# A change to a kernel

A Trainium2 kernel in raw Bass. Each change is traced through the code before it is run; then its result is given, and at the end why.

## The inputs

From the reference program:

~~~python
kernel_name = 'mk_prb_d1_jaxref_r4_e87aea'
_drawn_inputs = setup_inputs
def setup_inputs(seed: int=0):
    np.random.seed(seed)
    _w = jnp.asarray
    def _L0_attn_setup():
        import jax, jax.numpy as jnp
        import numpy as np
        B, S, D = (2, 512, 256)
        H = 16
        DK = 256
        DV = 256
        EPS = 1e-05
        key = jax.random.key(seed)
        k1, k2, k3, k4 = jax.random.split(key, 4)
        x = jax.random.normal(k1, (B, S, D), dtype=jnp.float32)
        Wq = jax.random.normal(k2, (DK, D), dtype=jnp.float32) * 0.02
        Wk = jax.random.normal(k3, (DK, D), dtype=jnp.float32) * 0.02
        Wv = jax.random.normal(k4, (DV, D), dtype=jnp.float32) * 0.02
        return {'x': x, 'Wq': Wq, 'Wk': Wk, 'Wv': Wv}
    _L0_attn_in = _L0_attn_setup()
    def _L0_ffn_setup():
        import jax, jax.numpy as jnp
        import numpy as np
        D_MODEL = 256
        HIDDEN = 1024
        NUM_EXPERTS = 8
        TOP_K = 2
        key = jax.random.key(seed)
        k_x, k_g, k_in, k_out = jax.random.split(key, 4)
        bound_in = 1.0 / HIDDEN
        bound_out = 1.0 / D_MODEL
        x = jax.random.normal(k_x, (2, 512, D_MODEL), dtype=jnp.float32)
        w_gate = jax.random.uniform(k_g, (NUM_EXPERTS, D_MODEL), dtype=jnp.float32, minval=-D_MODEL ** (-0.5), maxval=D_MODEL ** (-0.5))
        w_in = jax.random.uniform(k_in, (NUM_EXPERTS, HIDDEN, D_MODEL), dtype=jnp.float32, minval=-bound_in, maxval=bound_in)
        w_out = jax.random.uniform(k_out, (NUM_EXPERTS, D_MODEL, HIDDEN), dtype=jnp.float32, minval=-bound_out, maxval=bound_out)
        return {'x': x, 'w_gate': w_gate, 'w_in': w_in, 'w_out': w_out}
    _L0_ffn_in = _L0_ffn_setup()
    _d = {'L0_attn_x': _L0_attn_in['x'], 'L0_attn_Wq': _L0_attn_in['Wq'], 'L0_attn_Wk': _L0_attn_in['Wk'], 'L0_attn_Wv': _L0_attn_in['Wv'], 'L0_ffn_w_gate': _L0_ffn_in['w_gate'], 'L0_ffn_w_in': _L0_ffn_in['w_in'], 'L0_ffn_w_out': _L0_ffn_in['w_out']}
    _x0 = _d['L0_attn_x']
    _d['L0_attn_x'] = jax.random.normal(jax.random.fold_in(jax.random.key(seed), 1), (4, 1024, 256), dtype=_x0.dtype)
    del _x0
    return _d
def setup_inputs(seed=0):
    import zlib
    import numpy as np
    out = dict(_drawn_inputs(seed))
    spreads = {}
    factors = {'L0_attn_Wq': 8.0,
     'L0_attn_Wk': 8.0,
     'L0_attn_Wv': 8.0,
     'L0_ffn_w_gate': 22.411,
     'L0_ffn_w_in': 8.0,
     'L0_ffn_w_out': 8.0}
    for name, (base, spread) in spreads.items():
        noise = np.random.default_rng([zlib.crc32(name.encode()), seed]).standard_normal(out[name].shape)
        drawn = base * np.exp(spread * noise) if base else spread * noise
        out[name] = jnp.asarray(drawn.astype(out[name].dtype))
    for name, factor in factors.items():
        out[name] = (out[name] * factor).astype(out[name].dtype)
    return out
~~~

## The kernel

This version passes the check below. Parts that the changes do not touch are left out, as marked.

~~~python
import concourse.bass as bass
from concourse import mybir
from contextlib import ExitStack
FP32 = mybir.dt.float32
FP32R = mybir.dt.float32r
BF16 = mybir.dt.bfloat16
ALU = mybir.AluOpType
ACT = mybir.ActivationFunctionType
AX = mybir.AxisListType
P = 128
EPS = 1e-5
BIG = 3e38
def attention_and_experts(nc, x, wq_t, wk_t, wv_t, wg_t, w_in, w_out_t, out):
    BATCH, S, D = x.shape
    T = BATCH * S
    NT = T // P
    KT = D // P
    HEADS = 16
    DH = D // HEADS
    NB = HEADS * BATCH
    TB = T // NB
    G = D // DH
    POS = TB * G
    NKT = POS // P
    HALF = POS // 2
    TC = 4
    CH = TC * P
    NC = T // CH
    BC = CH // TB
# ... lines 30 to 39 stand in the diff
    EARLY = BATCH - 1
    Y1 = NT - NKT
# ... lines 42 to 52 stand in the diff
            return ctx.enter_context(nc.sbuf_tensor(name, shape, dt))
        def sem(name, n=None):
            if n is None:
                return ctx.enter_context(nc.semaphore(name))
            return [ctx.enter_context(nc.semaphore(f"{name}{i}")) for i in range(n)]
        acc = sb("acc", [P, NT, D])
        xn = sb("xn", [P, NT, D])
# ... lines 60 to 66 left out
        onesm = sb("onesm", [P, P])
        xnc = sb("xnc", [P, 2, TC, D])
        xth = sb("xth", [P, 2, KT, CH], FP32R)
# ... lines 70 to 73 left out
        part = sb("part", [P, 4, TC])
# ... lines 75 to 80 left out
        zero = sb("zero", [P, 8])
        spare = sb("spare", [P, 2, TC, D])
# ... lines 83 to 93 left out
        first = sb("first", [P, NT])
# ... lines 95 to 102 left out
        wp = sb("wp", [P, 4, POS])
        win = [wp[:, 2 * s, :].rearrange("p (h d) -> p h d", h=HU) for s in range(2)]
# ... lines 105 to 122 stand in the diff
        ystat = sb("ystat", [P, NT, 6])
        bmv = sb("bmv", [P, BATCH, 2])
        dev2 = sb("dev2", [P, BATCH])
        bmean = sb("bmean", [P, BATCH, 2])
# ... lines 127 to 129 left out
        ps = ctx.enter_context(nc.psum_tensor("ps", [P, 8, 512], FP32))
        XT_BANK = (0, 1)
        QK_BANK = (2, 3, 2, 3)
# ... lines 133 to 142 stand in the diff
        stats_done = sem("stats_done")
        part_done = sem("part_done")
# ... lines 145 to 154 left out
        xt_stored = sem("xt_stored", 2)
# ... lines 156 to 158 left out
        v_ready = sem("v_ready", 2)
# ... lines 160 to 164 left out
        gap_done = sem("gap_done")
        gexp_done = sem("gexp_done")
# ... lines 167 to 176 stand in the diff
        mh_done = sem("mh_done")
        ml_done = sem("ml_done")
        xtt_in = sem("xtt_in", XS)
        y_ready = sem("y_ready", E // 2)
        ff_added = sem("ff_added", E // 2)
        ff_sum = sem("ff_sum")
        att_const = sem("att_const")
# ... lines 184 to 201 stand in the diff
        fin_pe = sem("fin_pe")
        fin_pool = sem("fin_pool")
        zd_done = sem("zd_done")
# ... lines 205 to 217 stand in the diff
                       v_d[bass.ds(n * TB, TB), o, :])
        block = ctx.enter_context(nc.Block())
        @block.sync
        def _(sp):
# ... lines 222 to 224 left out
            def load_weights(e, s):
# ... lines 226 to 229 left out
                rows = bass.ds(e * HID + s * HU * P, HU * P)
# ... lines 231 to 257 left out
            for h in range(2):
                load_weights(E - 1, h)
            for p in range(2):
                sp.wait_ge(xt_stored[p], 32 * NC // 2)
# ... lines 262 to 310 stand in the diff
                sp.wait_ge(o_done, i + 1)
                sp.dma_start(out_v[:, TC * c + t:TC * c + t + n, :], outs[p][:, t:t + n]).then_inc(o_out[p], 16)
            for p in range(4):
                sp.wait_ge(o_out[p], 16 * sum(slot == p for _, slot, _, _ in pieces))
        @block.gpsimd
        def _(pool):
# ... lines 317 to 325 left out
            with pool.Fori(0, NC // 2) as k:
                for p in range(2):
                    c = 2 * k + p
                    pool.wait_ge(mv_done, 2 * (c + 1))
                    nc.gpsimd.tensor_tensor(veps[:], var[:], epst[:, 0:TC], ALU.add).then_inc(veps_done, 1)
                    pool.wait_ge(veps_done, c + 1)
                    nc.gpsimd.tensor_tensor(rstd[:], veps[:], mhalf[:, 0:TC], ALU.pow).then_inc(rstd_done, 1)
                    pool.wait_ge(xn_done, TC * (c + 1))
# ... lines 334 to 379 stand in the diff
                                        mhalf[:, 0:entries.stop - entries.start], ALU.pow).then_inc(fin_pool, 1)
            batch_rstd(0, slice(0, EARLY))
            residual(NB // 2 - 1)
            batch_rstd(1, slice(EARLY, BATCH))
        @block.scalar
        def _(act):
# ... lines 386 to 444 left out
                    chunk(2 * k + p, (k + p, 1 - p))
            chunk(NC - 2, (NC // 2 - 1, 1))
# ... lines 447 to 453 stand in the diff
                                  [:, :, bass.ds(c * CH + b * TB, TB)]).then_inc(dq_in[p], 16)
# ... lines 455 to 470 stand in the diff
            for p in range(2):
                act.wait_ge(xn_saved[p], NC // 2)
            act.wait_ge(ml_done, KT * E)
# ... lines 474 to 478 left out
                split_qk(2 * k + 1, 1, k)
# ... lines 480 to 510 stand in the diff
                first_tile = EARLY * TPB + TC * p
                for h in range(2):
                    t = slice(h * TC // 2, (h + 1) * TC // 2)
                    nc.scalar.activation(xnc[:, p, t], xn[:, first_tile + t.start:first_tile + t.stop, :], ACT.Identity,
                                         bias=bshift[:, EARLY:BATCH], scale=brstd[:, EARLY:BATCH]).then_inc(z_done, 1)
# ... lines 516 to 522 stand in the diff
                for t in range(TC):
                    nc.vector.bn_stats(st[:, t, :], acc[:, bass.ds(TC * c + t, 1), :].rearrange("p o d -> p (o d)")
# ... lines 525 to 605 left out
            def add_experts(t, banks):
                tile = acc[:, bass.ds(t, 1), :].rearrange("p o d -> p (o d)")
                for j in banks:
                    dve.wait_ge(y_ready[j], t + 1)
                    for h, total in enumerate((tile, odd[:])):
# ... lines 611 to 617 left out
                        else:
                            nc.vector.scalar_tensor_tensor(out=total, in0=product, scalar=gate, in1=total,
                                                           op0=ALU.mult, op1=ALU.add).then_inc(ff_added[j], 1)
                if banks[-1] == E // 2 - 1:
                    dve.wait_ge(ff_added[-1], 2 * t + 2)
# ... lines 623 to 683 stand in the diff
                    last_aggr = nc.vector.bn_aggr(bmv[:, b, :], ystat[:, b * TPB:(b + 1) * TPB, :].rearrange("p t s -> p (t s)"))
                last_aggr.then_inc(fin_d, 1)
# ... lines 686 to 692 stand in the diff
                                        ALU.subtract).then_inc(fin_d, 1)
                dve.wait_ge(fin_d, 7 * part + 3)
                nc.vector.tensor_tensor(dev2[:, entries], dev2[:, entries], dev2[:, entries], ALU.mult).then_inc(fin_d, 1)
# ... lines 696 to 702 stand in the diff
                nc.vector.scalar_tensor_tensor(out=bshift[:, entries], in0=bmean[:, entries, 0], scalar=-1.0,
# ... lines 704 to 712 stand in the diff
            dve.wait_ge(ff_sum, NT)
            dve.wait_ge(fin_d, 7)
            for c in range(EARLY * NC // BATCH):
# ... lines 716 to 718 left out
                nc.vector.tensor_scalar(xnc[:, p], xn[:, TC * c:TC * (c + 1), :], brstd[:, b:b + 1], bshift[:, b:b + 1],
                                        ALU.mult, ALU.add).then_inc(zd_done, 1)
                dve.wait_ge(zd_done, c + 1)
# ... lines 722 to 728 stand in the diff
            deviations(1, late)
            variances(1, late)
# ... lines 731 to 740 left out
        def _(pe):
            def transposes(c, k, p):
                pe.wait_ge(xn_done, TC * (c + 1))
                pe.wait_ge(xtl_done, KT * c)
                for kt in range(KT):
                    for t in range(TC):
                        last = nc.tensor.transpose(ps[:, XT_BANK[kt], t * P:(t + 1) * P],
                                                   xnc[:, p, t, kt * P:(kt + 1) * P], ident[:])
                    last.then_inc(xt_psum[p], 1)
            def project_qk(c, p):
                pe.wait_ge(xtl_done, KT * (c + 1))
                for o in range(4):
                    pe.wait_ge(qk_evac, 4 * c + o - 1 if o > 1 else 4 * c)
                    products = [(w, v, kt) for w, v in ((wqkh, xth), (wqkh, xtl), (wqkl, xth)) for kt in range(KT)]
                    for i, (w, v, kt) in enumerate(products):
                        last = nc.tensor.matmul(ps[:, QK_BANK[o], :], w[:, o // 2, kt, (o % 2) * P:(o % 2 + 1) * P],
                                                v[:, p, kt, :], start=i == 0, stop=i == len(products) - 1)
                    last.then_inc(qk_ready, 1)
            def project_v(c, p, t):
# ... lines 760 to 763 left out
                for i, (x_t, w, kt) in enumerate(products):
                    last = nc.tensor.matmul(ps[:, bank, 0:D + E], x_t[:, p, kt, t * P:(t + 1) * P], w[:, kt, :],
                                            start=i == 0, stop=i == len(products) - 1)
                last.then_inc(v_ready[t % 2], 1)
            def expert_product(e, s):
# ... lines 769 to 771 left out
                for dh in range(KT):
                    for h in range(HU):
                        last = nc.tensor.matmul(ps[:, M_BANK[dh], 0:D], win[s][:, h, dh * P:(dh + 1) * P],
# ... lines 775 to 801 left out
            def y_bank(t, slot, j):
                pe.wait_ge(ff_added[j], 2 * t)
                products = [(v, m, kt) for kt in range(KT) for v, m in ((xtth, mth), (xtth, mtl), (xttl, mth))]
                for i, (v, m, kt) in enumerate(products):
                    last = nc.tensor.matmul(ps[:, Y_BANK[j], :], v[:, slot, kt, :],
# ... lines 807 to 810 left out
            for h in range(2):
                pe.wait_ge(v_evac[h], 2 * NC)
                pe.wait_ge(lg_evac[h], 2 * NC)
            with pe.Fori(0, Y1 // XS) as k:
                for slot in range(XS):
# ... lines 816 to 888 stand in the diff
                for qt in range(NKT):
                    t = Y1 + NKT // 2 * n + qt // 2
                    if qt % 2 == 0:
# ... lines 892 to 910 stand in the diff
def build(nc, arrays, out_shape):
    args = [nc.dram_tensor(name, a.shape, mybir.dt.from_np(a.dtype), kind="ExternalInput").ap()
# ... lines 913 to 935 left out
~~~

## The check

Each version is built for the chip and then run in the instruction-level simulator with its race detector on. The run must end, and the outputs must be finite and agree with the reference within bounds. A version can fail by a data race, a semaphore race, a deadlock, NaN or inf, wrong values, a read of memory that it has not written, or a refusal by the build. The simulator fills memory that was never written with NaN and refuses most reads of bytes that still belong to an earlier tile.

## Change 1, to the kernel above

~~~diff
--- before.py
+++ after.py
@@ -30,10 +30,10 @@
     E, HID, _ = w_in.shape
     HU = HID // 2 // P
     VW = DH + 1
-    TERMS_Q = (0, 1, 2, 0, 1, 0)
-    TERMS_K = (0, 0, 0, 1, 1, 2)
-    FR = DH * len(TERMS_Q)
-    SR = FR + 3
+    TERMS = 3
+    FR = DH * TERMS
+    SR = FR + 2
+    ROWS = P // 2
     SLOTS = 4
     TPB = NT // BATCH
     XS = 4
@@ -42,11 +42,11 @@
     x_v = x.rearrange("a (t p) d -> p (a t) d", p=P)
     out_v = out.rearrange("a (t p) d -> p (a t) d", p=P)
     qk_d = nc.dram_tensor("qk_d", [2, KT * P, T], FP32, kind="Internal").ap()
-    third_d = nc.dram_tensor("third_d", [2, 3, NB * DH, POS], BF16, kind="Internal").ap()
+    feat_d = nc.dram_tensor("feat_d", [2, 2, NB * DH, POS], FP32, kind="Internal").ap()
     xth_d = nc.dram_tensor("xth_d", [KT, P, T], FP32, kind="Internal").ap()
     xtl_d = nc.dram_tensor("xtl_d", [KT, P, T], FP32, kind="Internal").ap()
     v_d = nc.dram_tensor("v_d", [T, 2, NKT * VW], FP32, kind="Internal").ap()
-    max_d = nc.dram_tensor("max_d", [2, P, 32], BF16, kind="Internal").ap()
+    max_d = nc.dram_tensor("max_d", [2, P, 32], FP32, kind="Internal").ap()
     ctx = ExitStack()
     with ctx:
         def sb(name, shape, dt=FP32):
@@ -105,18 +105,16 @@
         wout = [wp[:, 2 * s + 1, :].rearrange("p (h d) -> p h d", h=HU) for s in range(2)]
         dqk = [stage[:].rearrange("p k t -> p (k t)"), xnc[:].rearrange("p f t d -> p (f t d)")]
         dq = [[a[:, f * POS:(f + 1) * POS] for f in range(2)] for a in dqk]
-        room = [wp[:, i, :] for i in range(4)] + [spare[:, i].rearrange("p t d -> p (t d)") for i in range(2)]
-        room = [r.bitcast(BF16)[:, h * POS:(h + 1) * POS] for r in room for h in range(2)]
-        third = [[room[6 * p + 3 * f:6 * p + 3 * f + 3] for f in range(2)] for p in range(2)]
+        hi = [[wp[:, 2 * p + f, :].bitcast(FP32R) for f in range(2)] for p in range(2)]
         outs = [spare[:, i] for i in range(2)]
         outs += [stage[:, 2 * i:2 * i + 2].rearrange("p k (t d) -> p (k t) d", d=D) for i in range(2)]
-        qf = sb("qf", [SR, SLOTS, POS], BF16)
-        kf = sb("kf", [SR, SLOTS, POS], BF16)
+        qf = sb("qf", [P, SLOTS, POS], FP32R)
+        kf = xth[:].rearrange("p a k t -> p (a k) t")
         vb = sb("vb", [P, 2, NKT, VW])
         negm = sb("negm", [P, 2, NKT])
-        mrest = sb("mrest", [P, 2, NKT])
-        mpart = sb("mpart", [P, 2, 32], BF16)
-        mt32 = sb("mt32", [P, 2, 32], BF16)
+        mhi = sb("mhi", [P, 2, NKT], FP32R)
+        mpart = sb("mpart", [P, 2, 32])
+        mt32 = sb("mt32", [P, 2, 32])
         ot = sb("ot", [P, 4, 2, TB])
         rden = sb("rden", [P, 4, 4])
         att = sb("att", [P, D])
@@ -133,10 +131,10 @@
         V_BANK = (5, 6)
         M_BANK = (4, 7)
         MAX_BANK = (0, 2)
-        ST_BANK = (4, 5)
+        ST_BANK = (4, 5, 7)
         Y_BANK = (4, 5, 6, 7)
         PV_BANK = 6
-        TR_BANK = 7
+        MEAN_BANK = (1, 3)
         w_small = sem("w_small")
         x_in = sem("x_in", 2)
         const_step = sem("const_step")
@@ -167,10 +165,8 @@
         gates_done = sem("gates_done")
         dq_in = sem("dq_in", 2)
         hi_done = sem("hi_done", 2)
-        r1_done = sem("r1_done", 2)
-        mid_done = sem("mid_done", 2)
         lo_done = sem("lo_done", 2)
-        third_out = sem("third_out", 4)
+        feat_out = sem("feat_out", 4)
         w_in_s = sem("w_in_s", 2)
         first_half = sem("first_half")
         m_ready = sem("m_ready")
@@ -184,18 +180,16 @@
         feat_in = sem("feat_in", SLOTS)
         vb_in = sem("vb_in", 2)
         st_ready = sem("st_ready", 2)
-        exp_done = sem("exp_done", 2)
-        pv_done = sem("pv_done", 4)
+        exp_done = sem("exp_done")
+        pv_done = sem("pv_done")
         pv_evac = sem("pv_evac")
-        max_ready = sem("max_ready", 2)
-        max_done = sem("max_done", 2)
+        turn_ready = sem("turn_ready")
+        turn_done = sem("turn_done")
         msplit = sem("msplit")
         mt_done = sem("mt_done")
         mrow_out = sem("mrow_out", 2)
         mrow_in = sem("mrow_in", SLOTS)
-        tr_done = sem("tr_done")
         rden_done = sem("rden_done")
-        norm_done = sem("norm_done")
         y_done = sem("y_done")
         ystat_done = sem("ystat_done")
         fin_d = sem("fin_d")
@@ -205,13 +199,29 @@
         z_done = sem("z_done")
         o_done = sem("o_done")
         o_out = sem("o_out", 4)
+        max_turn, row_turn = {}, {}
+        def next_turn():
+            return len(max_turn) + len(row_turn)
+        for n in range(2):
+            for qt in range(NKT):
+                max_turn[n, qt] = next_turn()
+        for n in range(NB):
+            for qt in range(NKT):
+                if n + 2 < NB:
+                    max_turn[n + 2, qt] = next_turn()
+                if qt == 4 and n % 2 == 0 and n > 0:
+                    row_turn[n // 2 - 1] = next_turn()
+        row_turn[NB // 2 - 1] = next_turn()
         def feature_loads(n):
             block_rows = bass.ds(n * DH, DH)
-            for first_row, terms in ((0, 3), (3, 2), (5, 1)):
-                rows = slice(first_row * DH, (first_row + terms) * DH)
-                yield qf, rows, third_d[0, 0:terms, block_rows, :]
-                yield kf, rows, third_d[1, first_row // 2 if terms < 3 else 0, block_rows, :
-                                        ].unsqueeze(0).to_broadcast([terms, DH, POS])
+            for half in range(2):
+                first = half * ROWS
+                keys = slice(half * HALF, (half + 1) * HALF)
+                yield (qf, slice(first, first + 2 * DH), slice(0, POS),
+                       feat_d[0, 0, block_rows, :].unsqueeze(0).to_broadcast([2, DH, POS]))
+                yield qf, slice(first + 2 * DH, first + FR), slice(0, POS), feat_d[0, 1, block_rows, :]
+                yield kf, slice(first, first + 2 * DH), slice(0, HALF), feat_d[1, 0:2, block_rows, keys]
+                yield kf, slice(first + 2 * DH, first + FR), slice(0, HALF), feat_d[1, 0, block_rows, keys]
         def value_loads(n, par):
             for o in range(2):
                 yield (vb[o * TB:(o + 1) * TB, par].rearrange("p k v -> p (k v)"),
@@ -262,49 +272,48 @@
             with sp.Fori(1, Y1 // XS) as k:
                 for slot in range(XS):
                     next_xt(XS * k + slot, slot)
-            def features(n, slot):
-                for dst, rows, source in feature_loads(n):
-                    sp.dma_start(dst[rows, slot, :], source).then_inc(feat_in[slot], 16)
-            def values(n, par):
+            def features(n):
+                slot = n % SLOTS
+                for dst, rows, columns, source in feature_loads(n):
+                    sp.dma_start(dst[rows, slot, columns].bitcast(FP32), source).then_inc(feat_in[slot], 16)
+            def values(n):
+                par = n % 2
                 for dst, source in value_loads(n, par):
                     sp.dma_start(dst, source).then_inc(vb_in[par], 16)
-            def max_rows(slot, par, nth, gen_in, gen_slot):
-                sp.wait_ge(mt_done, nth + 1)
-                sp.wait_ge(mrow_in[(slot + 2) % SLOTS], 16 * gen_in)
+            def max_rows(n):
+                slot, par = n % SLOTS, n % 2
+                sp.wait_ge(mt_done, n + 1)
+                if n >= 2:
+                    before = n - 2
+                    sp.wait_ge(mrow_in[before % SLOTS], 32 * (before // SLOTS + 1))
                 sp.dma_start(max_d[par], mt32[:, par]).then_inc(mrow_out[par], 16)
-                sp.wait_ge(mrow_out[par], 16 * (gen_slot + 1))
-                for c in range(3):
-                    sp.dma_start(qf[FR + c:FR + c + 1, slot, :].rearrange("o (t q r) -> o t q r", q=4, r=32),
-                                 max_d[par].rearrange("(q c t) r -> c t q r", q=4, c=4)[c:c + 1]
+                sp.wait_ge(mrow_out[par], 16 * (n // 2 + 1))
+                for half in range(2):
+                    first = half * ROWS + FR
+                    sp.dma_start(qf[first:first + 2, slot, :].bitcast(FP32).rearrange("c (t q r) -> c t q r", q=4, r=32),
+                                 max_d[par].rearrange("(q c t) r -> c t q r", q=4, c=4)[0:2]
                                  ).then_inc(mrow_in[slot], 16)
+            sp.wait_ge(att_const, 2)
             for f in range(2):
-                sp.wait_ge(third_out[f], 48)
+                sp.wait_ge(feat_out[f], 32)
             for t in range(Y1, NT):
                 if t - Y1 < SLOTS:
-                    features(t - Y1, t - Y1)
+                    features(t - Y1)
                 next_xt(t, t % XS)
             sp.wait_ge(v_stored, 16 * NC)
-            values(0, 0)
-            max_rows(0, 0, 0, 0, 0)
-            for s in third_out:
-                sp.wait_ge(s, 48 * NC // 2)
-            def step(i, u):
-                n = SLOTS * i + u
-                sp.wait_ge(pv_done[3], 2 * n)
-                values(n + 1, (u + 1) % 2)
-                m = u + 1
-                max_rows(m % SLOTS, m % 2, n + 1, 3 * (i if u == 0 else i + (m - 2) // SLOTS + 1),
-                         2 * i + m // 2)
-            def step_features(i, u):
-                for h in range(2):
-                    sp.wait_ge(st_ready[h], NKT * (SLOTS * i + u + 1))
-                features(SLOTS * i + u + SLOTS, u)
-            with sp.Fori(0, NB // SLOTS - 1) as i:
-                for u in range(SLOTS):
-                    step(i, u)
-                    step_features(i, u)
-            for u in range(SLOTS - 1):
-                step(NB // SLOTS - 1, u)
+            values(0)
+            max_rows(0)
+            for s in feat_out:
+                sp.wait_ge(s, 32 * NC // 2)
+            for n in range(NB - 1):
+                if n:
+                    sp.wait_ge(pv_done, NKT * n)
+                values(n + 1)
+                max_rows(n + 1)
+                if n + SLOTS < NB:
+                    for half in range(2):
+                        sp.wait_ge(st_ready[half], NKT * (n + 1))
+                    features(n + SLOTS)
             pieces = [(c, c % 4, 0, TC) for c in range(EARLY * NC // BATCH)]
             pieces += [(c, c % 4, h * TC // 2, TC // 2) for c in range(EARLY * NC // BATCH, NC) for h in range(2)]
             for i, (c, p, t, n) in enumerate(pieces):
@@ -334,46 +343,39 @@
                     nc.gpsimd.tensor_tensor(xn[:, bass.ds(TC * c, TC), :], xnc[:, p],
                                             zero[:, 0:TC].unsqueeze(2).to_broadcast([P, TC, D]),
                                             ALU.add).then_inc(xn_saved[p], 1)
+            for p in range(2):
+                pool.wait_ge(v_ready[p], 2 * NC)
+                pool.wait_ge(xt_stored[p], 32 * NC // 2)
+            nc.gpsimd.memset(kf.bitcast(FP32), 1.0).then_inc(att_const, 1)
             with pool.Fori(0, NC // 2) as k:
                 for p in range(2):
                     for f in range(2):
                         pool.wait_ge(hi_done[f], 2 * k + p + 1)
-                        nc.gpsimd.tensor_tensor(dq[p][f], dq[p][f], third[p][f][0], ALU.subtract).then_inc(r1_done[f], 1)
-                    for f in range(2):
-                        pool.wait_ge(mid_done[f], 2 * k + p + 1)
-                        nc.gpsimd.tensor_tensor(third[p][f][2], dq[p][f], third[p][f][1],
-                                                ALU.subtract).then_inc(lo_done[f], 1)
-            def max_thirds(nth, par, gen):
-                for s in range(2):
-                    pool.wait_ge(max_done[s], 4 * (nth + 1))
-                pool.wait_ge(mt_done, nth - 1 if not isinstance(nth, int) else max(nth - 1, 0))
-                c0, c1, c2 = (mpart[:, par, 8 * c:8 * c + 8] for c in range(3))
-                nc.gpsimd.tensor_tensor(c0, negm[:, par], zero[:], ALU.add).then_inc(msplit, 1)
-                pool.wait_ge(msplit, 4 * nth + 1)
-                nc.gpsimd.tensor_tensor(mrest[:, par], negm[:, par], c0, ALU.subtract).then_inc(msplit, 1)
-                pool.wait_ge(msplit, 4 * nth + 2)
-                nc.gpsimd.tensor_tensor(c1, mrest[:, par], zero[:], ALU.add).then_inc(msplit, 1)
-                pool.wait_ge(msplit, 4 * nth + 3)
-                nc.gpsimd.tensor_tensor(c2, mrest[:, par], c1, ALU.subtract).then_inc(msplit, 1)
+                        nc.gpsimd.tensor_tensor(dq[p][f], dq[p][f], hi[p][f].bitcast(FP32), ALU.subtract).then_inc(lo_done[f], 1)
+            def max_halves(n):
+                par = n % 2
+                pool.wait_ge(turn_done, max_turn[n, NKT - 1] + 1)
+                if n >= 2:
+                    pool.wait_ge(mt_done, n - 1)
+                nc.gpsimd.tensor_tensor(mhi[:, par], negm[:, par], zero[:], ALU.add).then_inc(msplit, 1)
+                pool.wait_ge(msplit, 3 * n + 1)
+                nc.gpsimd.tensor_tensor(mpart[:, par, 0:NKT], mhi[:, par].bitcast(FP32), zero[:], ALU.add).then_inc(msplit, 1)
+                nc.gpsimd.tensor_tensor(mpart[:, par, NKT:2 * NKT], negm[:, par], mhi[:, par].bitcast(FP32),
+                                        ALU.subtract).then_inc(msplit, 1)
             def residual(pair):
-                pool.wait_ge(norm_done, pair + 1)
+                pool.wait_ge(turn_done, row_turn[pair] + 1)
                 nc.gpsimd.tensor_tensor(xn[:, bass.ds(pair, 1), :].rearrange("p o d -> p (o d)"),
                                         xn[:, bass.ds(pair, 1), :].rearrange("p o d -> p (o d)"),
                                         att[:], ALU.add).then_inc(y_done, 1)
             for p in range(2):
                 pool.wait_ge(xn_saved[p], NC // 2)
-            max_thirds(0, 0, 0)
-            max_thirds(1, 1, 0)
-            def pair_of_steps(j, residuals=True, maxima=True):
-                if residuals:
-                    residual(j - 1)
-                if maxima:
-                    max_thirds(2 * j + 2, 0, j + 1)
-                    max_thirds(2 * j + 3, 1, j + 1)
-            pair_of_steps(0, residuals=False)
-            with pool.Fori(1, NB // 2 - 1) as j:
-                pair_of_steps(j)
-            pair_of_steps(NB // 2 - 1, maxima=False)
+            max_halves(0)
+            max_halves(1)
+            for n in range(2, NB):
+                if n % 2 == 0 and n >= 4:
+                    residual(n // 2 - 2)
+                max_halves(n)
+            residual(NB // 2 - 2)
             def batch_rstd(part, entries):
                 pool.wait_ge(fin_d, 7 * part + 6)
                 nc.gpsimd.tensor_tensor(brstd[:, entries], bvar[:, entries],
@@ -447,7 +449,7 @@
             chunk(NC - 1)
             def load_qk(c, p, gen):
                 for f in range(2):
-                    act.wait_ge(third_out[2 * p + f], 48 * gen)
+                    act.wait_ge(feat_out[2 * p + f], 32 * gen)
                 for b in range(BC):
                     act.dma_start(dqk[p][b * DH:(b + 1) * DH].rearrange("d (g t) -> d g t", t=TB),
                                   qk_d.rearrange("f (g d) t -> d (f g) t", d=DH)
@@ -455,16 +457,11 @@
             def split_qk(c, p, gen):
                 act.wait_ge(dq_in[p], 16 * BC * (gen + 1))
                 for f in range(2):
-                    nc.scalar.copy(third[p][f][0], dq[p][f]).then_inc(hi_done[f], 1)
+                    nc.scalar.copy(hi[p][f], dq[p][f]).then_inc(hi_done[f], 1)
                 for f in range(2):
-                    act.wait_ge(r1_done[f], c + 1)
-                    nc.scalar.copy(third[p][f][1], dq[p][f]).then_inc(mid_done[f], 1)
-                for f in range(2):
-                    act.wait_ge(mid_done[f], c + 1)
                     act.wait_ge(lo_done[f], c + 1)
-                    for r in range(3):
-                        act.dma_start(third_d[f, r, bass.ds(c * P, P), :], third[p][f][r]
-                                      ).then_inc(third_out[2 * p + f], 16)
+                    for r, half in enumerate((hi[p][f].bitcast(FP32), dq[p][f])):
+                        act.dma_start(feat_d[f, r, bass.ds(c * P, P), :], half).then_inc(feat_out[2 * p + f], 16)
             act.wait_ge(gap_done, 1)
             nc.scalar.activation(ex[:], gap[:], ACT.Exp).then_inc(gexp_done, 1)
             act.wait_ge(stage_out, 16 * NC)
@@ -480,31 +477,30 @@
             load_qk(NC - 1, 1, NC // 2 - 1)
             split_qk(NC - 2, 0, NC // 2 - 1)
             split_qk(NC - 1, 1, NC // 2 - 1)
-            for s in third_out:
-                act.wait_ge(s, 48 * NC // 2)
-            def exps(n, kt):
-                for h in range(2):
-                    act.wait_ge(pv_done[kt % 4], 2 * n + kt // 4)
-                    act.wait_ge(st_ready[h], NKT * n + kt + 1)
-                    nc.scalar.activation(wp[:, kt % 4, h * HALF:(h + 1) * HALF], ps[:, ST_BANK[h], :],
-                                         ACT.Exp).then_inc(exp_done[h], 1)
-            def pv_out_at(i, u):
-                n = SLOTS * i + u
-                act.wait_ge(pv_done[3], 2 * n + 2)
-                act.wait_ge(tr_done, 2 * i + u // 2)
-                nc.scalar.copy(ot[:, :, u % 2, :], ps[:, PV_BANK, 0:4 * TB].rearrange("p (g t) -> p g t", t=TB)
+            for s in feat_out:
+                act.wait_ge(s, 32 * NC // 2)
+            def exps(n, j, h):
+                unit = NKT * n + 2 * j + h
+                for b in range(2):
+                    act.wait_ge(st_ready[b], unit + 1)
+                    used = NKT * n + 2 * j + b - 4
+                    if h == 0 and used >= 0:
+                        act.wait_ge(pv_done, used + 1)
+                    nc.scalar.activation(wp[:, j % 2 * 2 + b, h * HALF:(h + 1) * HALF], ps[:, ST_BANK[(2 * unit + b) % 3], :],
+                                         ACT.Exp).then_inc(exp_done, 1)
+            def pv_out(n):
+                act.wait_ge(pv_done, NKT * (n + 1))
+                if n >= 2:
+                    act.wait_ge(turn_ready, row_turn[n // 2 - 1] + 1)
+                nc.scalar.copy(ot[:, :, n % 2, :], ps[:, PV_BANK, 0:4 * TB].rearrange("p (g t) -> p g t", t=TB)
                                ).then_inc(pv_evac, 1)
-            def step(i, u, before=True):
-                for kt in range(NKT):
-                    exps(SLOTS * i + u, kt)
-                    if kt == 2 and before:
-                        pv_out_at(i if u else i - 1, (u - 1) % SLOTS)
-            for u in range(SLOTS):
-                step(0, u, before=u > 0)
-            with act.Fori(1, NB // SLOTS) as i:
-                for u in range(SLOTS):
-                    step(i, u)
-            pv_out_at(NB // SLOTS - 1, SLOTS - 1)
+            for n in range(NB):
+                for j in range(NKT // 2):
+                    exps(n, j, 0)
+                    exps(n, j, 1)
+                    if j == 0 and n:
+                        pv_out(n - 1)
+            pv_out(NB - 1)
             act.wait_ge(fin_d, 14)
             for p in range(2):
                 act.wait_ge(o_done, EARLY * NC // BATCH)
@@ -516,7 +512,6 @@
         @block.vector
         def _(dve):
             nc.vector.memset(vstage[:, :, :, :, DH:VW], 1.0).then_inc(ones_done, 1)
-            nc.vector.memset(kf[FR:SR, :, :], 1.0).then_inc(att_const, 1)
             nc.vector.memset(mpart[:], 0.0).then_inc(att_const, 1)
             def layernorm(c, k, p):
                 dve.wait_ge(x_in[p], 16 * (k + 1))
@@ -623,61 +618,51 @@
                     nc.vector.tensor_tensor(tile, tile, odd[:], ALU.add).then_inc(ff_sum, 1)
             with dve.Fori(0, Y1) as t:
                 add_experts(t, range(E // 2))
-            def maxima(nth, slot_gen, par, qt):
-                if qt == 0 and slot_gen is not None:
-                    dve.wait_ge(msplit, slot_gen)
-                dve.wait_ge(max_ready[qt % 2], 4 * nth + qt // 2 + 1)
-                b = MAX_BANK[qt % 2]
-                nc.vector.tensor_reduce(negm[:, par, qt:qt + 1], ps[:, b:b + 2, :].rearrange("p b c -> p (b c)"),
-                                        AX.X, ALU.max, negate=True).then_inc(max_done[qt % 2], 1)
-            def max_transpose(nth, par, gen):
-                dve.wait_ge(msplit, 4 * (nth + 1))
-                dve.wait_ge(mrow_out[par], 16 * gen)
-                nc.vector.transpose(mt32[:, par], mpart[:, par]).then_inc(mt_done, 1)
-            o = ps[:, TR_BANK, :].rearrange("p (g c v) -> p g c v", g=4, c=4)
-            def denominators(pair):
-                dve.wait_ge(tr_done, pair + 1)
+            def maxima(n, qt):
+                turn = max_turn[n, qt]
+                if qt == 0 and n >= 2:
+                    dve.wait_ge(msplit, 3 * (n - 1))
+                dve.wait_ge(turn_ready, turn + 1)
+                b = MAX_BANK[turn % 2]
+                nc.vector.tensor_reduce(negm[:, n % 2, qt:qt + 1], ps[:, b:b + 2, :].rearrange("p b c -> p (b c)"),
+                                        AX.X, ALU.max, negate=True).then_inc(turn_done, 1)
+            def max_transpose(n):
+                dve.wait_ge(msplit, 3 * (n + 1))
+                if n >= 2:
+                    dve.wait_ge(mrow_out[n % 2], 16 * (n // 2))
+                nc.vector.transpose(mt32[:, n % 2], mpart[:, n % 2]).then_inc(mt_done, 1)
+            def normalise(pair):
+                turn = row_turn[pair]
+                o = ps[:, MAX_BANK[turn % 2], :].rearrange("p (g c v) -> p g c v", g=4, c=4)
+                dve.wait_ge(turn_ready, turn + 1)
                 nc.vector.reciprocal(rden[:], o[:, :, :, DH]).then_inc(rden_done, 1)
-            def normalise(pair):
                 dve.wait_ge(rden_done, pair + 1)
-                dve.wait_ge(y_done, pair)
+                if pair:
+                    dve.wait_ge(y_done, pair)
                 nc.vector.tensor_tensor(att[:].rearrange("p (c g d) -> p g c d", c=4, g=4), o[:, :, :, 0:DH],
                                         rden[:].unsqueeze(3).to_broadcast([P, 4, 4, DH]), ALU.mult
-                                        ).then_inc(norm_done, 1)
+                                        ).then_inc(turn_done, 1)
             def statistics(pair):
                 dve.wait_ge(y_done, pair + 1)
-                nc.vector.bn_stats(ystat[:, bass.ds(pair, 1), :].rearrange("p o s -> p (o s)"),
-                                   xn[:, bass.ds(pair, 1), :].rearrange("p o d -> p (o d)")).then_inc(ystat_done, 1)
-            def step(i, u, pair=None, has_max=True, has_rows=True):
-                n = SLOTS * i + u
-                for qt in range(NKT):
-                    if has_max:
-                        maxima(n + 2, 4 * (n + 1), u % 2, qt)
-                    if qt == 1 and has_rows:
-                        max_transpose(n + 1, (u + 1) % 2, 2 * i + (u + 1) // 2)
-                    if pair is not None and u % 2 == 0 and qt == 3:
-                        denominators(pair)
-                    if pair is not None and u % 2 == 0 and qt == 5:
-                        normalise(pair)
-                    if pair is not None and u % 2 == 1 and qt == 3:
-                        statistics(pair)
+                nc.vector.bn_stats(ystat[:, pair, :], xn[:, pair, :]).then_inc(ystat_done, 1)
             for n in range(2):
                 for qt in range(NKT):
                     add_experts(Y1 + NKT // 2 * n + qt // 2, range(qt % 2 * 2, qt % 2 * 2 + 2))
                     if n == 1 and qt == NKT - 1:
                         dve.wait_ge(ff_added[-1], 2 * NT)
                         nc.vector.memset(ps[:, PV_BANK, 0:POS // 4], 0.0).then_inc(att_const, 1)
-                    maxima(n, None, n, qt)
+                    maxima(n, qt)
                     if n == 1 and qt == 1:
-                        max_transpose(0, 0, 0)
-            for u in range(SLOTS):
-                step(0, u, pair=0 if u >= 2 else None)
-            with dve.Fori(1, NB // SLOTS - 1) as i:
-                for u in range(SLOTS):
-                    step(i, u, pair=2 * i + u // 2 - 1)
-            last = NB // SLOTS - 1
-            for u in range(2):
-                step(last, u, pair=2 * last - 1)
+                        max_transpose(0)
+            for n in range(NB - 2):
+                for qt in range(NKT):
+                    maxima(n + 2, qt)
+                    if qt == 1:
+                        max_transpose(n + 1)
+                    if n % 2 == 0 and n and qt == 4:
+                        normalise(n // 2 - 1)
+                    if n % 2 == 1 and n > 1 and qt == 1:
+                        statistics((n - 1) // 2 - 1)
             def aggregate(part, entries):
                 dve.wait_ge(ystat_done, TPB * entries.stop)
                 for b in range(entries.start, entries.stop):
@@ -686,7 +671,7 @@
             def deviations(part, entries):
                 n = entries.stop - entries.start
                 dve.wait_ge(fin_pe, 2 * part + 1)
-                nc.vector.tensor_copy(bmean[:, entries], ps[:, 2 * part, 0:2 * n].rearrange("p (b s) -> p b s", s=2)
+                nc.vector.tensor_copy(bmean[:, entries], ps[:, MEAN_BANK[0], 0:2 * n].rearrange("p (b s) -> p b s", s=2)
                                       ).then_inc(fin_d, 1)
                 dve.wait_ge(fin_d, 7 * part + 2)
                 nc.vector.tensor_tensor(dev2[:, entries], bmv[:, entries, 0], bmean[:, entries, 0],
@@ -696,7 +681,7 @@
             def variances(part, entries):
                 dve.wait_ge(fin_pe, 2 * part + 2)
                 nc.vector.tensor_tensor(bvar[:, entries], bmean[:, entries, 1],
-                                        ps[:, 2 * part + 1, 0:entries.stop - entries.start], ALU.add).then_inc(fin_d, 1)
+                                        ps[:, MEAN_BANK[1], 0:entries.stop - entries.start], ALU.add).then_inc(fin_d, 1)
                 dve.wait_ge(fin_d, 7 * part + 5)
                 nc.vector.tensor_scalar(bvar[:, entries], bvar[:, entries], EPS, None, ALU.add).then_inc(fin_d, 1)
                 dve.wait_ge(fin_pool, part + 1)
@@ -704,9 +689,8 @@
                                                in1=brstd[:, entries], op0=ALU.mult, op1=ALU.mult).then_inc(fin_d, 1)
             early, late = slice(0, EARLY), slice(EARLY, BATCH)
             aggregate(0, early)
-            max_transpose(NB - 1, 1, NB // 2 - 1)
+            max_transpose(NB - 1)
             deviations(0, early)
-            denominators(NB // 2 - 2)
             normalise(NB // 2 - 2)
             variances(0, early)
             statistics(NB // 2 - 2)
@@ -722,7 +706,6 @@
                 if c >= 4:
                     dve.wait_ge(o_out[c % 4], 16)
                 nc.vector.tensor_tensor(outs[c % 4], xnc[:, p], acc[:, TC * c:TC * (c + 1), :], ALU.add).then_inc(o_done, 1)
-            denominators(NB // 2 - 1)
             normalise(NB // 2 - 1)
             statistics(NB // 2 - 1)
             aggregate(1, late)
@@ -816,73 +799,62 @@
                     pe.wait_ge(xtt_in[slot], 32 * (k + 1))
                     for j in range(E // 2):
                         y_bank(XS * k + slot, slot, j)
-            def max_scores(i, u, n, qt):
+            def half_rows(half, last):
+                return slice(half * ROWS, half * ROWS + last)
+            def free_turn(turn):
+                if turn >= 2:
+                    pe.wait_ge(turn_done, turn - 1)
+            def max_scores(n, qt):
+                u, turn = n % SLOTS, max_turn[n, qt]
                 if qt == 0:
-                    pe.wait_ge(feat_in[u], 96 * (i + 1))
-                pe.wait_ge(max_done[qt % 2], 4 * n + qt // 2)
-                for h in range(2):
-                    last = nc.tensor.matmul(ps[:, MAX_BANK[qt % 2] + h, :], qf[0:FR, u, qt * P:(qt + 1) * P],
-                                            kf[0:FR, u, h * HALF:(h + 1) * HALF], start=True, stop=True)
-                last.then_inc(max_ready[qt % 2], 1)
-            def scores(i, u, n, kt):
-                if kt == 0:
-                    pe.wait_ge(mrow_in[u], 48 * (i + 1))
-                for h in range(2):
-                    pe.wait_ge(exp_done[h], NKT * n + kt)
-                    nc.tensor.matmul(ps[:, ST_BANK[h], :], kf[0:SR, u, kt * P:(kt + 1) * P],
-                                     qf[0:SR, u, h * HALF:(h + 1) * HALF], start=True, stop=True
-                                     ).then_inc(st_ready[h], 1)
-            def sum_values(n, par, gen, kt):
-                if kt == 0:
-                    pe.wait_ge(vb_in[par], 32 * (gen + 1))
-                    pe.wait_ge(pv_evac, n)
-                for h in range(2):
-                    pe.wait_ge(exp_done[h], NKT * n + kt + 1)
-                for j in range(4):
-                    last = nc.tensor.matmul(ps[32 * j:32 * j + VW, PV_BANK, 0:POS // 4], vb[:, par, kt, :],
-                                            wp[:, kt % 4, j * (POS // 4):(j + 1) * (POS // 4)],
-                                            start=kt == 0, stop=kt == NKT - 1, tile_position=(0, 32 * j))
-                last.then_inc(pv_done[kt % 4], 1)
+                    pe.wait_ge(feat_in[u], 128 * (n // SLOTS + 1))
+                free_turn(turn)
+                for half in range(2):
+                    rows = half_rows(half, FR)
+                    last = nc.tensor.matmul(ps[:, MAX_BANK[turn % 2] + half, :], qf[rows, u, qt * P:(qt + 1) * P],
+                                            kf[rows, u, :], start=True, stop=True)
+                last.then_inc(turn_ready, 1)
+            def scores(n, j, h):
+                u, unit = n % SLOTS, NKT * n + 2 * j + h
+                if j == 0 and h == 0:
+                    pe.wait_ge(mrow_in[u], 32 * (n // SLOTS + 1))
+                if unit:
+                    pe.wait_ge(exp_done, 2 * unit - 1)
+                for half in range(2):
+                    rows = half_rows(half, SR)
+                    nc.tensor.matmul(ps[:, ST_BANK[(2 * unit + half) % 3], :], kf[rows, u, j * P:(j + 1) * P],
+                                     qf[rows, u, h * HALF:(h + 1) * HALF], start=True, stop=True
+                                     ).then_inc(st_ready[half], 1)
+            def sum_values(n, j, b):
+                if j == 0 and b == 0:
+                    pe.wait_ge(vb_in[n % 2], 32 * (n // 2 + 1))
+                    if n:
+                        pe.wait_ge(pv_evac, n)
+                pe.wait_ge(exp_done, 2 * (NKT * n + 2 * j + 1) + b + 1)
+                for c in range(4):
+                    last = nc.tensor.matmul(ps[32 * c:32 * c + VW, PV_BANK, 0:POS // 4], vb[:, n % 2, j + b * NKT // 2, :],
+                                            wp[:, j % 2 * 2 + b, c * (POS // 4):(c + 1) * (POS // 4)],
+                                            start=j == 0 and b == 0, stop=j == NKT // 2 - 1 and b == 1,
+                                            tile_position=(0, 32 * c))
+                last.then_inc(pv_done, 1)
             def to_token_rows(pair):
+                turn = row_turn[pair]
                 pe.wait_ge(pv_evac, 2 * pair + 2)
-                pe.wait_ge(norm_done, pair)
+                free_turn(turn)
                 for g in range(4):
-                    last = nc.tensor.transpose(ps[:, TR_BANK, g * P:(g + 1) * P],
+                    last = nc.tensor.transpose(ps[:, MAX_BANK[turn % 2], g * P:(g + 1) * P],
                                                ot[:, g].rearrange("p b t -> p (b t)"), ident[:])
-                last.then_inc(tr_done, 1)
+                last.then_inc(turn_ready, 1)
             def mean_over_partitions(part, entries, which):
                 n = entries.stop - entries.start
                 if which == 0:
                     pe.wait_ge(fin_d, 7 * part + 1)
-                    nc.tensor.matmul(ps[:, 2 * part, 0:2 * n], onesm[:], bmv[:, entries, :].rearrange("p b s -> p (b s)"),
+                    nc.tensor.matmul(ps[:, MEAN_BANK[0], 0:2 * n], onesm[:], bmv[:, entries, :].rearrange("p b s -> p (b s)"),
                                      start=True, stop=True).then_inc(fin_pe, 1)
                 else:
                     pe.wait_ge(fin_d, 7 * part + 4)
-                    nc.tensor.matmul(ps[:, 2 * part + 1, 0:n], onesm[:], dev2[:, entries], start=True, stop=True
+                    nc.tensor.matmul(ps[:, MEAN_BANK[1], 0:n], onesm[:], dev2[:, entries], start=True, stop=True
                                      ).then_inc(fin_pe, 1)
-            def step(i, u, pair=None, before=True, has_max=True):
-                n = SLOTS * i + u
-                for kt in range(0, NKT, 2):
-                    scores(i, u, n, kt)
-                    if has_max:
-                        for t in (kt, kt + 1):
-                            max_scores(i + (u + 2) // SLOTS, (u + 2) % SLOTS, n + 2, t)
-                    late = not has_max and kt != 2
-                    if not late:
-                        scores(i, u, n, kt + 1)
-                    if kt == 2 and not before:
-                        pe.wait_ge(att_const, 3)
-                    if u == 2 and not has_max and kt in (2, 6):
-                        mean_over_partitions(0, slice(0, EARLY), kt // 6)
-                    for t in (kt - 2, kt - 1):
-                        if late and t == kt - 1:
-                            scores(i, u, n, kt + 1)
-                        if kt:
-                            sum_values(n, u % 2, 2 * i + u // 2, t)
-                        elif before:
-                            sum_values(n - 1, (u - 1) % 2, 2 * i + (u - 1) // 2, NKT + t)
-                    if kt == 2 and pair is not None:
-                        to_token_rows(pair)
             pe.wait_ge(qk_evac, 4 * NC)
             pe.wait_ge(att_const, 2)
             for n in range(2):
@@ -892,19 +864,26 @@
                         pe.wait_ge(xtt_in[t % XS], 32 * (t // XS + 1))
                     for j in range(qt % 2 * 2, qt % 2 * 2 + 2):
                         y_bank(t, t % XS, j)
-                    max_scores(0, n, n, qt)
-            for j in range(2):
+                    max_scores(n, qt)
+            for j in range(E // 2):
                 pe.wait_ge(ff_added[j], 2 * NT)
-            for u in range(SLOTS):
-                step(0, u, pair=0 if u == 2 else None, before=u > 0)
-            with pe.Fori(1, NB // SLOTS - 1) as i:
-                for u in range(SLOTS):
-                    step(i, u, pair=2 * i + u // 2 - 1 if u % 2 == 0 else None)
-            last_i = NB // SLOTS - 1
-            for u in range(SLOTS):
-                step(last_i, u, pair=2 * last_i + u // 2 - 1 if u % 2 == 0 else None, has_max=u < 2)
-            for t in (NKT - 2, NKT - 1):
-                sum_values(NB - 1, 1, NB // 2 - 1, t)
+            pe.wait_ge(att_const, 3)
+            for n in range(NB):
+                for j in range(NKT // 2):
+                    for h in range(2):
+                        scores(n, j, h)
+                        if n + 2 < NB:
+                            max_scores(n + 2, 2 * j + h)
+                        if j == 2 and h == 0 and n % 2 == 0 and n:
+                            to_token_rows(n // 2 - 1)
+                        if n == NB - 2 and j in (1, 3) and h == 0:
+                            mean_over_partitions(0, slice(0, EARLY), j // 2)
+                        if j:
+                            sum_values(n, j - 1, h)
+                        elif n:
+                            sum_values(n - 1, NKT // 2 - 1, h)
+            for b in range(2):
+                sum_values(NB - 1, NKT // 2 - 1, b)
             to_token_rows(NB // 2 - 1)
             for which in range(2):
                 mean_over_partitions(1, slice(EARLY, BATCH), which)
~~~

### Trace

1. The diff in order.
 - Constants: TERMS=3, FR=48, SR=50, ROWS=64.
 - DRAM: `feat_d` FP32 replaces `third_d`; `max_d` becomes FP32.
 - SBUF: `hi` is FP32R over `wp`; `qf` is [128,4,1024] FP32R; `kf` is a view of `xth`; `mhi`, `mpart`, `mt32` change.
 - PSUM: ST_BANK (4,5,7), MEAN_BANK (1,3); TR_BANK goes, and token rows share MAX_BANK.
 - Semaphores: single `exp_done`, `pv_done`, `turn_ready`, `turn_done`; `feat_out` replaces `third_out`.
 - `max_turn`/`row_turn` number the MAX_BANK uses; `feature_loads` issues 8 DMAs.
 - SP, Pool, ACT, DVE and PE attention loops are rewritten and unrolled; Pool, not DVE, memsets `kf`.

2. Sizes: NB=64, NKT=8, POS=1024, HALF=512, NC=8, NT=32, Y1=24, EARLY=3. The old `qf` and `kf` took 8 KiB each; the new `qf` takes 16 KiB. `mpart` and `mt32` each add 128 bytes, and `mhi` replaces `mrest`. Growth is about 256 bytes.

3. Could `kf` overwrite a live `xth`? Pool waits `v_ready[p]` ≥ 16 (two tiles of each parity per chunk, 8 chunks, so final) and `xt_stored[p]` ≥ 128 (32 per chunk, 4 chunks per p, final). PE matmuls complete in program order per the Trainium skill's TensorE page. The call order of `project_qk` against `project_v` is left out. xtl work is behind the `xtl_done` wait of PE. Nothing printed reads `xth` later.

4. Can `att_const` ≥ 2 be met without the `kf` memset? Increments are Pool's, DVE's `mpart`, and DVE's PV bank memset. The third follows maxima(1,6), which needs `turn_ready` from `max_scores`, which PE reaches only past `att_const` ≥ 2 and `feat_in`. At that time only the first two exist, so the value 2 means both.

5. Feature content. For half 0, q rows 0-31 are hi,hi and 32-47 lo; k rows 0-31 are hi,lo and 32-47 hi. This yields hi·hi + hi·lo + lo·hi. Half 1 repeats it at 64-111 with keys 512-1023. Rows 48-49 and 112-113 of `kf` keep 1.0; the same `qf` rows receive the two max parts. Eight DMAs give 128, as `feat_in` 128*(n//4+1) expects. Every row of 0:50 and 64:114 is written before use. Row tiles start at 0 and 64, legal positions.

6. Splitting. ACT writes `hi`, Pool subtracts after `hi_done`, ACT waits `lo_done` c+1 and issues two DMAs, 32 per chunk. `load_qk` waits 32*gen before reusing the buffer; its split follows, so `hi` is safe too. `wp` is free of expert weights after `ml_done` 16. SP's first wait of 32 covers chunk 0, blocks 0-7, enough for features 0-3; 128 covers everything later.

7. ST banks. Score index i=2*unit+half uses i%3. Unit 0: banks 4,5. Unit 1: bank 7, then 4, after `exp_done` ≥ 1. Unit 2 uses indices 4,5 (banks 5,7) after `exp_done` ≥ 3, so index 1 and index 2 are both read. Last unit 511: indices 1022, 1023, wait 1021, prior users 1019 and 1020. ACT may still read index 2unit-1, in the third bank. No bank × quadrant meeting, and the two row tiles of one unit always write different banks.

8. `wp` slots. exps(n,j,0) waits `pv_done` used+1 with used=8n+2j+b-4, the count for (n,j-2,b). For n=1,j=0,b=0 that is 4, which is (0,2,0), the same slot 0. sum_values waits 2*(8n+2j+1)+b+1: for (0,0,0) it is 3, index 2 being h=1,b=0. For (63,3,1) it is 1024, the final value. Value tile j+4b matches keys b*512+j*128.

9. Cycle between PE and ACT? At PE (n,0,1), sum_values(n-1,3,1) raises `pv_done` to 8n; ACT, after exps(n,0,1), performs pv_out(n-1) and gives `pv_evac` n; PE needs it at (n,1,0). scores(n,1,0) needs `exp_done` 16n+3, ahead of that pv_out. For n=2, pv_out(2) waits for row_turn[0], issued at PE (2,2,0), before block 3. It closes.

10. Turn order. Setup inserts row_turn[n//2-1] after max_turn[n+2,4]; PE at j=2,h=0 (qt=4) does max_scores then to_token_rows; DVE does maxima then normalise at qt 4. At n=62 no maxima remain, turn row_turn[30] follows max_turn[63,7], and then row_turn[31]. free_turn waits turn-1, meaning turn-2 is done, the previous user of that bank pair. Counts agree at both ends.

11. Pool order. max_halves(n) waits the last maximum of n and `mt_done` n-1; residual(n//2-2) needs a normalise in DVE iteration n-2 at qt 4, before maxima(n,7). statistics(p) at n=2p+3 needs residual(p), queued behind max_halves(2p+3), whose maxima came in iteration 2p+1. At the end: residual(29), 62, 63, residual(30), batch_rstd(0), residual(31). DVE issues what these wait for in the same order. `msplit` 3(n-1) before maxima(n,0) protects `negm`.

12. SP slots. max_rows(n) waits `mrow_in` of n-2 at 32 per block (two DMAs), freeing `max_d[par]`; `qf` slot rows are free because features(n) waited `st_ready` 8*(n-3). values(n+1) waits `pv_done` 8n, freeing `vb` of n-1. max_scores(n+2) in block n needs features issued in SP step n-2, which waits only on scores of n-2. No cycle.

13. The tail. At PE n=62, j=1 mean 0 waits `fin_d` 1 and writes bank 1, whose maxima precede aggregate on DVE. j=2 issues token rows 30 (bank 0 or 2); j=3 waits `fin_d` 4, given after max_transpose(63), which needs only Pool and mrow_out[1] ≥ 496 from SP step 60. Normalise 30 reads bank 0 or 2 while PE writes 3. Part 1 waits `fin_d` 8, after variances 0 read bank 3.

14. Is any new operand refused? Pool writes FP32R into `mhi`; DVE transposes 4-byte 32×32 blocks; the max-row DMA now has a leading count of 2 with t,q,r behind it. The Trainium skill does not say that any of these is illegal; 64 bytes of zero columns fill the rest of each parity of `mpart`. DMA dtypes match through bitcasts. The low parts are residuals of a rounded high part, so precision stays close to fp32; an error in the maximum cancels in the normalisation.

15. Forecast: every reuse found has an exact wait. The riskiest new access is the memset of `kf` over `xth`, closed by `pool.wait_ge(v_ready[p], 2 * NC)` with `xt_stored`. Residual doubt lies in the build's treatment of the four-dimensional row DMA and the FP32R operands. A pass is expected.

Verdict before the run: it passes the check (chance of passing: 80 in 100).

### Result

The version passed the check.

## Why change 1 passed

A near version failed with a data race:

~~~text
RaceCondition: Serialization hazard (Pool instruction with Q7 core 2 writing SBUF partitions 32-47 then Pool instruction with Q7 core 0 writing SBUF partitions 32-47): the earlier instruction is Pool instruction #47 and engine Pool is only synchronized with Pool instructions through #46 when the current instruction issues; two Q7 cores both reading, or both writing, the same 16 SBUF partitions at the same time can corrupt data and hang the Pool engine (seen on trn2 hardware). Make the Pool engine wait for the earlier instruction's completion before it issues the current one.
Earlier instruction:
[cut]
~~~

From that version to this one (the hunks that bear on the fault; 12 others are left out):

~~~diff
--- before.py
+++ after.py
@@ -346,6 +347,5 @@
                 pool.wait_ge(v_ready[p], 2 * NC)
                 pool.wait_ge(xt_stored[p], 32 * NC // 2)
-            for half in range(2):
-                nc.gpsimd.memset(kf[half * ROWS + 2 * DH:(half + 1) * ROWS].bitcast(FP32), 1.0).then_inc(att_const, 1)
+            nc.gpsimd.memset(kf.bitcast(FP32), 1.0).then_inc(att_const, 1)
             with pool.Fori(0, NC // 2) as k:
                 for p in range(2):
~~~

The most fragile place is Pool's memset of the new `kf`. Before it, Pool's loop issues the copy that increments `xn_saved[p]`, an operand on all 128 partitions from start 0. Nothing printed between the loop and the memset waits for `xn_saved`. The two Pool waits there, on `v_ready[p]` and `xt_stored[p]`, order the memset after PE's reads and the stores of `xth`, not after Pool's own last copy.

`nc.gpsimd.memset(kf.bitcast(FP32), 1.0)` keeps the case right. It also starts at partition 0, so each Q7 core serves the same partitions as before and keeps its own order.

The near version wrote `kf[half * ROWS + 2 * DH:(half + 1) * ROWS]`, which starts at partition 32 and then at 96. With cores counted from the start partition, core 0 takes 32-47, where core 2 worked in the earlier instruction. That is the message's pair: "core 2 writing SBUF partitions 32-47 then ... core 0". Instruction #47 is likely the last `xn` copy, and the later one the start-32 memset; Pool was synchronised only through #46.

The rule that two cores may not both write the same 16 partitions comes from the message. The Trainium skill's GPSIMD page adds that consecutive Pool instructions are no barrier between cores. The simulator pass does not settle the chip.

The trace in hindsight. The forecast was right, but the real risk was not reached. Steps 3 and 15 picked the right instruction, the `kf` memset, yet closed it only against PE and the stores. No step looked at the preceding Pool instruction or at the start partition, and the waits that step 15 names stand in the near version too, where they did not prevent the fault.

Step 12 is false in "which waits only on scores of n-2". That SP step first waits `pv_done` 8*(n-2), and `max_rows(n-1)` waits `mt_done` n, `mrow_in` and `mrow_out`. These come from block n-2 or earlier, so no cycle follows.

Step 3 leaned on left-out lines for `project_qk` and the `xtl` work. The result settles step 14's doubts, the FP32R operands and the four-dimensional row DMA, for the build and simulator only.

To carry over. When a change adds a Pool instruction, compare its start partition with that of the unwaited Pool instruction before it. Where the two operands share partitions, a different start can give the same 16 partitions to another Q7 core, even if the tensors differ, and waits on other engines' semaphores need not cover that pair.
